# A change to a kernel

A Trainium2 kernel in raw Bass. Each change is traced through the code before it is run; then its result is given, and at the end why.

## The inputs

From the reference program:

~~~python
kernel_name = 'mk_adj_resnorm_d2_adj_r2_d1f286'
~~~

The reference program's inputs, by name, type and shape:

~~~text
x: float32 [128, 64, 256]
adj: bool [128, 64, 64]
L0_gnn_Wq: float32 [256, 256]
L0_gnn_bq: float32 [256]
L0_gnn_Wk: float32 [256, 256]
L0_gnn_bk: float32 [256]
L0_gnn_Wv: float32 [256, 256]
L0_gnn_bv: float32 [256]
L0_gnn_Wo: float32 [256, 256]
L0_gnn_bo: float32 [256]
L1_gnn_W: float32 [4, 256, 256]
L1_gnn_bW: float32 [4, 256]
L1_gnn_attn: float32 [4, 256, 256]
L1_gnn_A_w: float32 [256, 1024]
L1_gnn_fc_w: float32 [256, 256]
L1_gnn_g1_w: float32 [256, 256]
L1_gnn_g2_w: float32 [256, 256]
L1_gnn_gbias: float32 [256]
~~~

## The kernel

This version passes the check below. Parts that the changes do not touch are left out, as marked.

~~~python
import numpy as np
import concourse.bass as bass
from concourse import mybir
from contextlib import ExitStack
F32 = mybir.dt.float32
F32R = mybir.dt.float32r
BF16 = mybir.dt.bfloat16
U8 = mybir.dt.uint8
ACT = mybir.ActivationFunctionType
ALU = mybir.AluOpType
AX = mybir.AxisListType
GRAPHS, S, D = 128, 64, 256
P = 128
HEADS, HD = 8, 32
H2 = 4
NG = 8
NP = NG // 2
TOK = NG * S
GROUPS = GRAPHS // NG
DC = D // P
JB = HEADS // 2
KC = H2 * DC
# ... lines 23 to 25 left out
BANKS = 4
# ... lines 27 to 33 left out
def stage_kernel(nc, x, xT, adjS, adjT, masks, eye, wq, bq, wk, bk, wv, bv, wo, bo,
                 Wn, WT, bWrow, attn, AwT, fcn, fcT, g1T, g2T, gb, out):
    ctx = ExitStack()
    with ctx:
        def sem(name):
            return ctx.enter_context(nc.semaphore(name))
        place = [0]
        def at(name, shape, dt, offset):
            return nc.alloc_sbuf_tensor_at(name, shape, dt, offset=offset)
# ... lines 43 to 52 left out
        def sb(name, shape, dt=F32):
            return at(name, shape, dt, region(size(shape, dt)))
# ... lines 55 to 64 left out
        r_bias = sb("r_bias", [P, KC])
# ... lines 66 to 68 left out
        gb_all = sb("gb_all", [P, D])
        ident = sb("ident", [P, P])
        identb = sb("identb", [P, P], BF16)
        mask_static = sb("mask_static", [P, JB - 1, S], BF16)
        eye2 = sb("eye2", [P, S])
        half = sb("half", [P, NP])
        r_x, r_qk, r_S, r_PT = region(8192), region(8192), region(8192), region(8192)
        r_T, r_Wh, r_gate, r_s = region(32768), region(16384), region(8192), region(8192)
        x_hi = at("x_hi", [P, DC, TOK], F32R, r_x)
        x_lo = at("x_lo", [P, DC, TOK], F32R, r_x + 4096)
        qT = at("qT", [P, DC, TOK], F32, r_qk)
        kT = at("kT", [P, DC, TOK], F32, r_qk + 4096)
        Abuf = at("Abuf", [P, NP, H2, P], F32, r_qk)
        probs = at("probs", [P, JB, TOK], F32, r_S)
        at_hi = at("at_hi", [P, DC, TOK], F32R, r_S)
        at_lo = at("at_lo", [P, DC, TOK], F32R, r_S + 4096)
        haT_hi = at("haT_hi", [P, DC, TOK], F32R, r_S)
        haT_lo = at("haT_lo", [P, DC, TOK], F32R, r_S + 4096)
# ... lines 87 to 94 stand in the diff
        gate = at("gate", [P, NP, 2 * D], F32, r_gate)
        s_all = at("s_all", [P, H2, TOK], F32, r_s)
        ha = at("ha", [P, NP, D], F32, r_s)
        res = at("res", [P, NP, D], F32, r_s + 4096)
        v = sb("v", [P, NP, D])
        y = sb("y", [P, NP, D])
        h = sb("h", [P, NP, D])
        hT_hi, hT_lo = pair("hT", [P, DC, TOK])
# ... lines 103 to 109 stand in the diff
        mv1 = sb("mv1", [P, NP, 2])
        rstd1 = sb("rstd1", [P, NP])
        stats2 = sb("stats2", [P, NP, 6])
        mv2 = sb("mv2", [P, NP, 2])
        rstd2 = sb("rstd2", [P, NP])
        W_nat = at("W_nat", [P, DC, H2, D + 1], F32, r_T)
        attn_nat = at("attn_nat", [P, DC, H2, D], F32, r_T + 8256)
        M1 = at("M1", [P, DC, H2, D + 1], F32, r_T + 16448)
        fc_nat = at("fc_nat", [P, DC, D], F32, r_T + 24704)
        g1_raw = at("g1_raw", [P, DC, D], F32, r_T + 26752)
        b_diag = at("b_diag", [P, DC, H2, P], F32, r_s)
        u_cols = at("u_cols", [P, DC, P], F32, r_T + 28800)
        raw_q, raw_k, raw_v, raw_o = (at(n, [P, DC, D], F32, r_S + 2048 * i)
                                      for i, n in enumerate(("raw_q", "raw_k", "raw_v", "raw_o")))
        raw_W = at("raw_W", [P, DC, H2 * D], F32, r_Wh)
        raw_A = at("raw_A", [P, KC, D], F32, r_Wh + 8192)
        raw_fc = at("raw_fc", [P, DC, D], F32, r_gate)
        raw_g2 = at("raw_g2", [P, DC, D], F32, r_gate + 2048)
        raw_m = at("raw_m", [P, JB - 1, S], F32, r_gate + 4096)
        assert base + place[0] <= nc.sbuf_usable_end, (base, place[0], nc.sbuf_usable_end)
        bankA = [ctx.enter_context(nc.psum_tensor(f"bankA{b}", [P, 512], F32)) for b in range(BANKS)]
        bankB = [ctx.enter_context(nc.psum_tensor(f"bankB{b}", [P, 512], F32)) for b in range(BANKS)]
        fullA, takenA, fullB, takenB = ([sem(f"{n}{b}") for b in range(BANKS)]
                                        for n in ("fullA", "takenA", "fullB", "takenB"))
        early_in = [sem(f"early_in{n}") for n in range(4)]
        nat_in, late_in, const_in, gate_in, rows_in = (
            sem(n) for n in ("nat_in", "late_in", "const_in", "gate_in", "rows_in"))
        xT_in, x_in, adjS_in, adjT_in, stored = (sem(n) for n in ("xT_in", "x_in", "adjS_in", "adjT_in", "stored"))
        early_hi, late_hi, weights_ready, zeroed, prod_full, prod_read, b_placed, consts_ready = (
            sem(n) for n in ("early_hi", "late_hi", "weights_ready", "zeroed", "prod_full", "prod_read",
                             "b_placed", "consts_ready"))
        M1_ready, G_hi, FF_hi, U_placed, U_hi = (sem(n) for n in ("M1_ready", "G_hi", "FF_hi", "U_placed", "U_hi"))
        x_hi_ready, x_ready, or_ready, mask_ready, xb_ready = (
            sem(n) for n in ("x_hi_ready", "x_ready", "or_ready", "mask_ready", "xb_ready"))
        max_ready, exp_ready, sum_ready, den_ready, probs_ready = (
            sem(n) for n in ("max_ready", "exp_ready", "sum_ready", "den_ready", "probs_ready"))
# ... lines 146 to 154 stand in the diff
                             "rstd2_ready", "out_ready"))
        def spot(tiles, name):
            n = tiles.index(name)
            return n % BANKS, n // BANKS, len(tiles[n % BANKS::BANKS])
        def before(which, name, g):
            b, u, n = spot(TILES[which], name)
            if name in ("hT0", "hT1"):
                if isinstance(g, int) and g == GROUPS - 1:
                    return b, n * GROUPS
                g = g + 1
            return b, g * n + u
# ... lines 166 to 169 left out
        def bank_of(which, name):
            return BANK[which][spot(TILES[which], name)[0]]
        def claim(pe, which, name, g):
            b, count = before(which, name, g)
            if not isinstance(count, int) or count > 0:
                pe.wait_ge(TAKEN[which][b], count)
            return BANK[which][b]
        def filled(ins, which, name):
            ins.then_inc(FULL[which][spot(TILES[which], name)[0]], 1)
        def await_tile(eng, which, name, g):
            b, count = before(which, name, g)
            eng.wait_ge(FULL[which][b], count + 1)
            return BANK[which][b]
        def take(ins, which, name):
            ins.then_inc(TAKEN[which][spot(TILES[which], name)[0]], 1)
        def await_taken(eng, which, name, g):
            b, count = before(which, name, g)
            eng.wait_ge(TAKEN[which][b], count + 1)
        def steps(A, B, more, run):
            for stage, step in (("AB", "T and score"), ("B", "T"), ("L", "norm"), ("B", "s"), ("AB", "softmax"),
# ... lines 190 to 193 left out
                if (stage, step) not in run:
                    continue
                if stage == "AB":
                    run[stage, step](A, B)
                    continue
                g = {"A": A, "B": B, "N": A + 1 if more else None, "S": 0 if B is None and more else None,
                     "L": None if B is None or (isinstance(B, int) and B == 0) else B - 1}[stage]
                if g is not None:
                    run[stage, step](g)
        def whole(eng, run):
            for first in (("N", "x"), ("N", "qk"), ("setup", "g1 fc"), ("N", "v")):
                if first in run:
                    run[first](0)
            steps(0, None, True, run)
            steps(1, 0, True, run)
            with eng.Fori(2, GROUPS - 1) as i:
# ... lines 210 to 218 stand in the diff
            eng.sem_inc(passed, 1)
        def of_graph(t, c, b):
            return t[:, c, :].rearrange("p (q b s) -> p q b s", q=NP, b=2)[:, :, b, :]
        block = ctx.enter_context(nc.Block())
        @block.sync
        def _(sp):
            def load(dst, src, s):
                sp.dma_start(dst, src).then_inc(s, 16)
            def xT_load(g):
                load(x_raw[:], xT[bass.ds(g, 1)].rearrange("o p c t -> (o p) c t"), xT_in)
            def adjS_load(g):
                for half_ in range(2):
                    load(adjS_u8[half_ * S:half_ * S + S], adjS[bass.ds(g, 1)].rearrange("o s b t -> (o s) b t"), adjS_in)
            def x_load(g):
                load(y[:], x[bass.ds(g, 1)].rearrange("o p t d -> t (o p) d"), x_in)
            load(raw_q[:], wq, early_in[0])
            xT_load(0)
            load(raw_k[:], wk, early_in[1])
            for dst, src in ((bias_q, bq), (bias_k, bk), (bias_v, bv), (ident, eye)):
                load(dst[:], src, const_in)
            load(raw_m[:], masks, const_in)
            for half_ in range(2):
                load(eye2[half_ * S:half_ * S + S], eye[0:S, 0:S], const_in)
            load(fc_nat[:], fcn, gate_in)
            load(g1_raw[:], g1T, gate_in)
            load(raw_v[:], wv, early_in[2])
            adjS_load(0)
            load(raw_o[:], wo, early_in[3])
            load(W_nat[:], Wn, nat_in)
            load(attn_nat[:], attn, nat_in)
            x_load(0)
            for dst, src, n in ((bo_all, bo, D), (bW_all, bWrow, H2 * D), (gb_all, gb, D)):
                load(dst[:], src.to_broadcast([P, n]), rows_in)
            load(raw_W[:], WT, late_in)
            load(raw_A[:], AwT, late_in)
            load(raw_fc[:], fcT, late_in)
# ... lines 255 to 267 stand in the diff
                        await_taken(sp, "A", f"attn{c}{b}", g - 1)
                carried(sp)
                xT_load(g)
                sp.wait_ge(or_ready, g)
                carried(sp)
                adjS_load(g)
            def x_next(g):
                sp.wait_ge(h_ready, g * NP)
                carried(sp)
                x_load(g)
            def store(g):
                sp.wait_ge(out_ready, g * NP + NP)
                carried(sp)
                sp.dma_start(out[bass.ds(g, 1)].rearrange("o p t d -> t (o p) d"), res[:]).then_inc(stored, 16)
            def turn(A, B, more):
                if B is not None:
# ... lines 284 to 296 left out
            sp.wait_ge(stored, 16 * GROUPS)
        @block.tensor
        def _(pe):
# ... lines 300 to 303 left out
            def dense(out, terms):
                for n, (a, b, asel, bsel) in enumerate(terms):
                    ins = product(out, a, b, asel, bsel, n == 0, n == len(terms) - 1)
                return ins
            def M1_products(g):
                pe.wait_ge(nat_in, 16 * 2)
                for n in range(H2 * DC):
# ... lines 311 to 313 left out
                    for oc in range(DC):
                        ins = pe.matmul(bankB[n % BANKS][:, 0:D + 1], attn_nat[:, oc, hh, pc * P:pc * P + P],
                                        W_nat[:, oc, hh, :], start=oc == 0, stop=oc == DC - 1)
                    ins.then_inc(prod_full, 1)
            def G_products(g):
                pe.wait_ge(M1_ready, H2 * DC)
                for n in range(H2 * DC):
                    hh, dc = n // DC, n % DC
                    if n >= BANKS:
                        pe.wait_ge(prod_read, n - BANKS + 1)
                    for pc in range(DC):
                        ins = pe.matmul(bankB[n % BANKS][:, 0:D + 1], M1[:, pc, hh, dc * P:dc * P + P],
                                        W_nat[:, pc, hh, :], start=pc == 0, stop=pc == DC - 1)
                    ins.then_inc(prod_full, 1)
            def r_products(g):
                pe.wait_ge(prod_read, H2 * DC)
                for n in range(KC):
                    for pc in range(DC):
                        ins = pe.matmul(bankB[0][:, n:n + 1], W_nat[:, pc, n // DC, (n % DC) * P:(n % DC) * P + P],
                                        M1[:, pc, n // DC, D:D + 1], start=pc == 0, stop=pc == DC - 1)
                ins.then_inc(prod_full, 1)
                pe.wait_ge(b_placed, H2)
                for n in range(H2 * DC):
                    ins = pe.matmul(bankB[1][:, 0:1], b_diag[:, n % DC, n // DC, :], M1[:, n % DC, n // DC, D:D + 1],
                                    start=n == 0, stop=n == H2 * DC - 1)
                ins.then_inc(prod_full, 1)
            end = filled
# ... lines 341 to 350 left out
            def values(g):
                if isinstance(g, int) and g == 0:
                    pe.wait_ge(weights_ready, 3)
                for t2 in range(2):
                    claim(pe, "A", f"v{t2}", g)
                    for q in range(2):
                        p = 2 * t2 + q
                        ins = dense(bank_of("A", f"v{t2}")[:, q * D:q * D + D], [
# ... lines 359 to 361 left out
            def mask_scores(g):
# ... lines 363 to 370 left out
                for n in ("q0", "q1", "k0", "k1"):
                    await_taken(pe, "A", n, g)
            def scores(g, graphs):
                for b in graphs:
                    for c in range(DC):
                        for j in range(JB):
                            rows = slice(HD * j, HD * j + HD)
                            ins = pe.matmul(bank_of("A", f"score{j}")[c * S:c * S + S, b * S:b * S + S],
# ... lines 379 to 382 left out
            def probs_T(g):
                for j in range(JB):
                    pe.wait_ge(probs_ready, g * JB + (j + 1))
                    claim(pe, "A", f"probT{j}", g)
                    for p in range(NP):
                        ins = pe.transpose(bank_of("A", f"probT{j}")[:, p * P:p * P + P], probs[:, j, p * P:p * P + P], ident[:])
                    end(ins, "A", f"probT{j}")
            def attention(g):
                for j in range(JB):
                    await_taken(pe, "A", f"probT{j}", g)
                for t2 in range(2):
                    await_taken(pe, "A", f"v{t2}", g)
                for c in range(DC):
# ... lines 396 to 398 left out
                    for p in range(NP):
                        for j in range(JB):
                            for b in range(2):
                                ins = pe.matmul(bank_of("A", f"attn{c}{b}")[HD * j:HD * j + HD, p * S:p * S + S],
# ... lines 403 to 406 left out
            def project(g):
                if isinstance(g, int) and g == 0:
                    pe.wait_ge(weights_ready, 4)
                for c in range(DC):
                    for b in range(2):
                        await_taken(pe, "A", f"attn{c}{b}", g)
                for t2 in range(2):
                    claim(pe, "A", f"y{t2}", g)
                    for q in range(2):
                        p = 2 * t2 + q
                        ins = dense(bank_of("A", f"y{t2}")[:, q * D:q * D + D], [
# ... lines 418 to 420 left out
            def transposed(src, which, names):
                for c in range(DC):
                    claim(pe, which, names[c], names[2])
                    for p in range(NP):
                        ins = pe.transpose(bank_of(which, names[c])[:, p * P:p * P + P], src[:, p, c * P:c * P + P], ident[:])
                    end(ins, which, names[c])
            def gate_weights(g):
                pe.wait_ge(gate_in, 16 * 2)
                for c in range(DC):
                    bank = claim(pe, "A", f"hT{c}", -1)
                    for oc in range(DC):
                        ins = pe.matmul(bank[:, 0:D], fc_nat[:, oc, c * P:c * P + P], g1_raw[:, oc, :],
                                        start=oc == 0, stop=oc == DC - 1)
                    filled(ins, "A", f"hT{c}")
            def h_T(g):
                pe.wait_ge(h_ready, g * NP + NP)
                transposed(h, "A", ("hT0", "hT1", g))
            SCORES_FROM = KC // 2
            def s_rows(g):
                if isinstance(g, int) and g == 0:
                    pe.wait_ge(prod_read, H2 * DC + 2)
                    pe.wait_ge(weights_ready, 9)
                for c in range(DC):
                    await_taken(pe, "A", f"hT{c}", g)
                claim(pe, "B", "s", g)
# ... lines 446 to 452 stand in the diff
                    for k in range(DC)]), "B", f"T{n}")
            def T_and_scores(A, B):
                if B is not None:
# ... lines 456 to 462 stand in the diff
                        at = (n - SCORES_FROM) * NG // (KC - SCORES_FROM)
                        scores(A, range(at, (n + 1 - SCORES_FROM) * NG // (KC - SCORES_FROM)))
            def W_h(g):
                for p in range(NP):
                    for name, w, off in (("WhL", Wt, 0), ("WhR", Wt, 2 * D), ("gate", FF, 0)):
                        claim(pe, "B", f"{name}{p}", g)
                        end(dense(bank_of("B", f"{name}{p}")[:], [
                            ((hT_hi, hT_lo), w, lambda t, k=k: t[:, k, p * P:p * P + P],
                             lambda t, k=k: t[:, k, off:off + 2 * D]) for k in range(DC)]), "B", f"{name}{p}")
# ... lines 472 to 486 stand in the diff
                        ins = pe.matmul(bank_of("B", f"cat{n}")[:, p * P:p * P + P], Wh[:, p, n * P:n * P + P],
                                        Abuf[:, p, n // DC, :], start=True, stop=True)
                    end(ins, "B", f"cat{n}")
            def h_a(g):
                for t2 in range(2):
                    claim(pe, "B", f"ha{t2}", g)
                    for q in range(2):
                        p = 2 * t2 + q
                        for k in range(KC):
                            if p == 0:
                                await_taken(pe, "B", f"cat{k}", g)
                            ins = product(bank_of("B", f"ha{t2}")[:, q * D:q * D + D], (cat_hi, cat_lo), Aw,
                                          lambda t: t[:, k, p * P:p * P + P], lambda t: t[:, k, :], k == 0, k == KC - 1)
                    end(ins, "B", f"ha{t2}")
            def ha_T(g):
                for t2 in range(2):
                    await_taken(pe, "B", f"ha{t2}", g)
                transposed(ha, "B", ("haT0", "haT1", g))
            def gate_z(g):
                for c in range(DC):
                    await_taken(pe, "B", f"haT{c}", g)
                for t2 in range(2):
                    claim(pe, "B", f"z{t2}", g)
                    for q in range(2):
                        p = 2 * t2 + q
                        ins = dense(bank_of("B", f"z{t2}")[:, q * D:q * D + D], [
# ... lines 513 to 521 left out
        def _(act):
# ... lines 523 to 538 left out
            def qk(g):
                for n, dst, bias in (("q", qT, bias_q), ("k", kT, bias_k)):
                    for c in range(DC):
                        bank = await_tile(act, "A", f"{n}{c}", g)
                        take(act.activation(dst[:, c, :], bank[:], ACT.Identity, bias=bias[:, c:c + 1]),
                             "A", f"{n}{c}")
            def values(g):
                for t2 in range(2):
                    bank = await_tile(act, "A", f"v{t2}", g)
                    take(act.activation(v[:, 2 * t2:2 * t2 + 2, :], bank[:].rearrange("p (q d) -> p q d", q=2),
                                        ACT.Copy), "A", f"v{t2}")
            def exps(g):
                for j in range(JB):
                    await_taken(act, "A", f"score{j}", g)
                    act.activation(probs[:, j, :], probs[:, j, :], ACT.Exp, scale=SCALE).then_inc(exp_ready, 1)
            def probs_T(g):
                for j in range(JB):
                    bank = await_tile(act, "A", f"probT{j}", g)
                    take(act.activation(PT[:, j, :, :], bank[:].rearrange("p (q s) -> p q s", q=NP), ACT.Copy),
                         "A", f"probT{j}")
            def attention(g):
                for c in range(DC):
                    for b in range(2):
                        bank = await_tile(act, "A", f"attn{c}{b}", g)
                        act.activation(of_graph(at_hi, c, b), bank[:, 0:NP * S].rearrange("p (q s) -> p q s", q=NP),
                                       ACT.Identity, bias=bias_v[:, c:c + 1]).then_inc(at_hi_ready, 1)
            def h_T(g):
                for c in range(DC):
                    bank = await_tile(act, "A", f"hT{c}", g)
                    act.activation(hT_hi[:, c, :], bank[:], ACT.Copy).then_inc(hT_hi_ready, 1)
            def T_and_s(g):
                bank = await_tile(act, "B", "s", g)
                if not isinstance(g, int) or g > 0:
                    act.wait_ge(s_ready, g * H2)
# ... lines 573 to 580 stand in the diff
                for p in range(NP):
                    bank = await_tile(act, "B", f"gate{p}", g)
                    take(act.activation(gate[:, p, :], bank[:], ACT.Copy), "B", f"gate{p}")
# ... lines 584 to 590 stand in the diff
                    act.activation(cat_hi[:, n, :], bank[:], ACT.Relu).then_inc(cat_hi_ready, 1)
            def h_a(g):
                for t2 in range(2):
                    bank = await_tile(act, "B", f"ha{t2}", g)
                    take(act.activation(ha[:, 2 * t2:2 * t2 + 2, :], bank[:].rearrange("p (q d) -> p q d", q=2),
                                        ACT.Copy), "B", f"ha{t2}")
            def ha_T(g):
                for c in range(DC):
                    bank = await_tile(act, "B", f"haT{c}", g)
                    act.activation(haT_hi[:, c, :], bank[:], ACT.Copy).then_inc(haT_hi_ready, 1)
            def gate_z(g):
                for t2 in range(2):
                    await_taken(act, "B", f"z{t2}", g)
                    part = gate[:, 2 * t2:2 * t2 + 2, D:2 * D]
                    act.activation(part, part, ACT.Tanh, scale=0.5).then_inc(gate_tanh, 1)
# ... lines 606 to 625 left out
        def _(dve):
            def mask(g):
# ... lines 628 to 642 left out
            def G_low(g):
                for n in range(H2 * DC):
# ... lines 645 to 648 left out
                    dve.tensor_tensor(G[1][:, dc, part], bankB[n % BANKS][:, 0:D], G[0][:, dc, part].bitcast(F32),
                                      ALU.subtract).then_inc(prod_read, 1)
# ... lines 651 to 654 left out
            def late(g):
                dve.wait_ge(prod_full, 2 * H2 * DC + 1)
                dve.tensor_copy(r_bias[:], bankB[0][:, 0:KC]).then_inc(prod_read, 1)
                dve.wait_ge(prod_full, 2 * H2 * DC + 2)
                dve.tensor_copy(s0[:], bankB[1][:, 0:1]).then_inc(prod_read, 1)
                for n, (w, raw) in enumerate(((Wt, raw_W), (Aw, raw_A), (FF, raw_fc), (G2, raw_g2))):
                    dve.wait_ge(late_hi, n + 1)
                    hi, lo = (t[:, :, 0:D] if w is FF else t[:] for t in w)
                    dve.tensor_tensor(lo, raw[:], hi.bitcast(F32), ALU.subtract).then_inc(weights_ready, 1)
                dve.wait_ge(rows_in, 16 * 3)
            def low(out, bank, hi, which, name, bias=0.0, op=ALU.add):
                take(dve.scalar_tensor_tensor(out=out, in0=bank, scalar=bias, in1=hi.bitcast(F32), op0=op,
                                              op1=ALU.subtract), which, name)
            def gate_weights(g):
                for c in range(DC):
                    bank = await_tile(dve, "A", f"hT{c}", -1)
                    hi, lo = (t[:, c, D:2 * D] for t in FF)
# ... lines 672 to 699 stand in the diff
                    view = bank[:].rearrange("p (b t) -> p b t", b=NG)
                    dve.tensor_reduce(mx[:, j, :], view, AX.X, ALU.max).then_inc(max_ready, 1)
                    dve.wait_ge(max_ready, A * JB + (j + 1))
                    take(dve.tensor_tensor(probs[:, j, :].rearrange("p (b t) -> p b t", b=NG), view,
                                           mx[:, j, :].unsqueeze(2).to_broadcast([P, NG, S]), ALU.subtract),
                         "A", f"score{j}")
                def total(j):
                    dve.wait_ge(exp_ready, A * JB + (j + 1))
                    dve.tensor_reduce(den[:, j, :], probs[:, j, :].rearrange("p (b t) -> p b t", b=NG), AX.X,
                                      ALU.add).then_inc(sum_ready, 1)
                    dve.wait_ge(sum_ready, A * JB + (j + 1))
                    dve.reciprocal(den[:, j, :], den[:, j, :]).then_inc(den_ready, 1)
                def Wh_out(p):
                    for name, dst, bias in (("WhL", Wh[:, p, 0:2 * D], bW_all[:, 0:2 * D]),
                                            ("WhR", Wh[:, p, 2 * D:4 * D], bW_all[:, 2 * D:4 * D])):
                        bank = await_tile(dve, "B", f"{name}{p}", B)
                        take(dve.tensor_tensor(dst, bank[:], bias, ALU.add), "B", f"{name}{p}")
                for f, n in ((shift, 0), (shift, 1), (Wh_out, 0), (shift, 2), (total, 0), (shift, 3),
                             (Wh_out, 1), (total, 1), (total, 2), (Wh_out, 2), (total, 3), (Wh_out, 3)):
                    if (B if f is Wh_out else A) is not None:
                        f(n)
# ... lines 721 to 734 stand in the diff
            def attention(g):
                for c in range(DC):
                    for b in range(2):
                        dve.wait_ge(at_hi_ready, g * 4 + (2 * c + b + 1))
                        bank = bank_of("A", f"attn{c}{b}")[:, 0:NP * S].rearrange("p (q s) -> p q s", q=NP)
                        low(of_graph(at_lo, c, b), bank, of_graph(at_hi, c, b), "A", f"attn{c}{b}", bias_v[:, c:c + 1])
            def cat_low(g):
                for n in range(KC):
                    dve.wait_ge(cat_hi_ready, g * KC + (n + 1))
                    low(cat_lo[:, n, :], bank_of("B", f"cat{n}")[:], cat_hi[:, n, :], "B", f"cat{n}", 0.0, ALU.max)
            def moments(g, src, stats, mv, stats_sem, mv_sem):
                for p in range(NP):
                    dve.bn_stats(stats[:, p, :], src[:, p, :]).then_inc(stats_sem, 1)
                dve.wait_ge(stats_sem, g * NP + NP)
                carried(dve)
                for p in range(NP):
                    dve.bn_aggr(mv[:, p, :], stats[:, p, :]).then_inc(mv_sem, 1)
            def residual(g):
                dve.wait_ge(xb_ready, g + 1)
                for t2 in range(2):
                    bank = await_tile(dve, "A", f"y{t2}", g)
# ... lines 756 to 758 left out
                for t2 in range(2):
                    await_taken(dve, "A", f"y{t2}", g)
                moments(g, y, stats1, mv1, stats1_ready, mv1_ready)
            def normed(g, dst, src, mv, rstd, rstd_sem, done_sem):
                dve.wait_ge(rstd_sem, g + 1)
                for p in range(NP):
                    dve.tensor_scalar(dst[:, p, :], src[:, p, :], mv[:, p, 0:1], rstd[:, p:p + 1], ALU.subtract,
                                      ALU.mult).then_inc(done_sem, 1)
            def h_a(g):
                for t2 in range(2):
                    part = slice(2 * t2, 2 * t2 + 2)
                    await_taken(dve, "B", f"ha{t2}", g)
                    dve.tensor_tensor(res[:, part, :], h[:, part, :], ha[:, part, :], ALU.add).then_inc(g_ready, 1)
                    dve.tensor_tensor(gate[:, part, 0:D], gate[:, part, 0:D], ha[:, part, :], ALU.subtract) \
                       .then_inc(g_ready, 1)
            def h_T(g):
                if not isinstance(g, int) or g > 0:
                    dve.wait_ge(g_ready, g * 4)
# ... lines 777 to 780 left out
            def ha_T(g):
                for c in range(DC):
                    dve.wait_ge(haT_hi_ready, g * DC + (c + 1))
                    low(haT_lo[:, c, :], bank_of("B", f"haT{c}")[:], haT_hi[:, c, :], "B", f"haT{c}")
            def gate_z(g):
                dve.wait_ge(gate_biased, g + 1)
                for t2 in range(2):
                    bank = await_tile(dve, "B", f"z{t2}", g)
                    part = gate[:, 2 * t2:2 * t2 + 2, D:2 * D]
                    take(dve.tensor_tensor(part, bank[:].rearrange("p (q d) -> p q d", q=2), part, ALU.add),
                         "B", f"z{t2}")
            def gated(g, t2):
                part = slice(2 * t2, 2 * t2 + 2)
                dve.wait_ge(gate_tanh, g * 2 + (t2 + 1))
                if t2 == 0:
                    dve.wait_ge(g_ready, g * 4 + 4)
                dve.scalar_tensor_tensor(out=gate[:, part, 0:D], in0=gate[:, part, D:2 * D], scalar=1.0,
                                         in1=gate[:, part, 0:D], op0=ALU.add, op1=ALU.mult).then_inc(e_ready, 1)
                dve.wait_ge(e_ready, g * 2 + (t2 + 1))
                dve.scalar_tensor_tensor(out=res[:, part, :], in0=gate[:, part, 0:D], scalar=0.5,
                                         in1=res[:, part, :], op0=ALU.mult, op1=ALU.add).then_inc(res_ready, 1)
                dve.wait_ge(res_ready, g * 2 + (t2 + 1))
            def norm(g):
                for t2 in range(2):
                    gated(g, t2)
                moments(g, res, stats2, mv2, stats2_ready, mv2_ready)
# ... lines 807 to 826 stand in the diff
                    pool.wait_ge(stored, g * 16)
                for hh in range(H2):
                    carried(pool)
                    pool.partition_broadcast(s_all[:, hh, :], s_row[32 * hh:32 * hh + 1, :]).then_inc(s_ready, 1)
                    pool.wait_ge(s_ready, g * H2 + (hh + 1))
            def probs_scaled(g):
                if isinstance(g, int) and g == 0:
                    pool.wait_ge(rows_in, 16 * 3)
                pool.wait_ge(x_in, g * 16 + 16)
                pool.tensor_tensor(y[:], y[:], bo_all[:, 0:D].unsqueeze(1).to_broadcast([P, NP, D]), ALU.add) \
                    .then_inc(xb_ready, 1)
                for j in range(JB):
                    pool.wait_ge(den_ready, g * JB + (j + 1))
                    view = probs[:, j, :].rearrange("p (b t) -> p b t", b=NG)
                    pool.tensor_tensor(view, view, den[:, j, :].unsqueeze(2).to_broadcast([P, NG, S]), ALU.mult) \
                        .then_inc(probs_ready, 1)
            def root(g, mv, rstd, mv_sem, var_sem, rstd_sem):
                pool.wait_ge(mv_sem, g * NP + NP)
                carried(pool)
                pool.tensor_scalar(rstd[:], mv[:, :, 1], EPS, None, ALU.add).then_inc(var_sem, 1)
                pool.wait_ge(var_sem, g + 1)
                pool.tensor_tensor(rstd[:], rstd[:], half[:], ALU.pow).then_inc(rstd_sem, 1)
            def gate_bias(g):
                if isinstance(g, int) and g == 0:
                    pool.wait_ge(rows_in, 16 * 3)
                for p in range(NP):
                    await_taken(pool, "B", f"gate{p}", g)
# ... lines 854 to 860 stand in the diff
    import concourse.bacc as _bacc
    from concourse.bass_utils import run_bass_kernel_spmd as _run
    a = {k: np.asarray(t) for k, t in inputs.items()}
    x, adj = a["x"], a["adj"]
    def by_chunk(w):
        return w.reshape(-1, P, w.shape[-1]).transpose(1, 0, 2)
    def heads_first(w):
        return w.reshape(JB, 2, HD, -1).transpose(1, 0, 2, 3).reshape(D, -1)
    sq = np.arange(S)
    r, f = sq // 8, sq % 8
    dr, df = np.abs(r[:, None] - r[None]), np.abs(f[:, None] - f[None])
    diag = np.eye(S, dtype=bool)
    static = [df == 0, dr == 0, (r[:, None] - f[:, None]) == (r - f)[None], (r[:, None] + f[:, None]) == (r + f)[None],
              ((dr == 2) & (df == 1)) | ((dr == 1) & (df == 2)) | diag, (dr <= 1) & (df <= 1)]
    masks = np.where(np.stack(static), 0.0, -NEG).astype(np.float32)
    masks = masks.reshape(JB - 1, 2, S, S).transpose(1, 2, 0, 3).reshape(P, JB - 1, S)
    W, bW = a["L1_gnn_W"], a["L1_gnn_bW"]
    arrays = {
# ... lines 879 to 885 stand in the diff
        "wk": by_chunk(heads_first(a["L0_gnn_Wk"]).T), "bk": heads_first(a["L0_gnn_bk"]).reshape(DC, P).T,
        "wv": by_chunk(heads_first(a["L0_gnn_Wv"]).T), "bv": heads_first(a["L0_gnn_bv"]).reshape(DC, P).T,
        "wo": by_chunk(heads_first(a["L0_gnn_Wo"].T)), "bo": a["L0_gnn_bo"].reshape(1, D),
        "Wn": np.concatenate([W, bW[:, :, None]], axis=2).reshape(H2, DC, P, D + 1).transpose(2, 1, 0, 3),
        "WT": by_chunk(W.transpose(2, 0, 1).reshape(D, H2 * D)),
        "bWrow": bW.reshape(1, H2 * D),
        "attn": a["L1_gnn_attn"].reshape(H2, DC, P, D).transpose(2, 1, 0, 3),
        "AwT": by_chunk(a["L1_gnn_A_w"].T),
        "fcn": by_chunk(a["L1_gnn_fc_w"]),
        "fcT": by_chunk(a["L1_gnn_fc_w"].T),
        "g1T": by_chunk(a["L1_gnn_g1_w"].T),
        "g2T": by_chunk(a["L1_gnn_g2_w"].T),
        "gb": a["L1_gnn_gbias"].reshape(1, D),
# ... lines 899 to 907 left out
~~~

## The check

Each version is built for the chip and then run in the instruction-level simulator with its race detector on. The run must end, and the outputs must be finite and agree with the reference within bounds. A version can fail by a data race, a semaphore race, a deadlock, NaN or inf, wrong values, a read of memory that it has not written, or a refusal by the build. The simulator fills memory that was never written with NaN and refuses most reads of bytes that still belong to an earlier tile.

## Change 1, to the kernel above

~~~diff
--- before.py
+++ after.py
@@ -87,8 +87,9 @@
         PT = at("PT", [P, JB, NP, P], F32, r_PT)
         x_raw = at("x_raw", [P, DC, TOK], F32, r_PT)
         s_row = at("s_row", [P, TOK], F32, r_PT + 4096)
-        T_hi = at("T_hi", [P, DC, H2, TOK], F32R, r_T)
-        T_lo = at("T_lo", [P, DC, H2, TOK], F32R, r_T + 16384)
+        T = at("T", [P, DC, H2, TOK], F32, r_T + 16384)
+        hT = at("hT", [P, DC, TOK], F32, r_T)
+        edges = at("edges", [P, NP, H2, S], F32, r_T + 4096)
         cat_hi = at("cat_hi", [P, KC, TOK], F32R, r_T)
         cat_lo = at("cat_lo", [P, KC, TOK], F32R, r_T + 16384)
         Wh = at("Wh", [P, NP, H2 * D], F32, r_Wh)
@@ -103,7 +104,7 @@
         adjS_u8 = sb("adjS_u8", [P, NG, S], U8)
         adj_or = sb("adj_or", [P, NG, S], BF16)
         mask_dyn = adj_or
-        adjT_u8 = sb("adjT_u8", [P, NP, P], U8)
+        adjT_u8 = sb("adjT_u8", [P, NP, S], U8)
         mx = sb("mx", [P, JB, NG])
         den = sb("den", [P, JB, NG])
         stats1 = sb("stats1", [P, NP, 6])
@@ -146,9 +147,9 @@
         at_hi_ready, stats1_ready, mv1_ready, var1_ready, rstd1_ready, h_ready, hT_hi_ready = (
             sem(n) for n in ("at_hi_ready", "stats1_ready", "mv1_ready", "var1_ready", "rstd1_ready",
                              "h_ready", "hT_hi_ready"))
-        edges_zeroed, gate_biased = sem("edges_zeroed"), sem("gate_biased")
-        s_ready, T_hi_ready, tanh_ready, A_ready, cat_hi_ready, haT_hi_ready, g_ready, gate_tanh = (
-            sem(n) for n in ("s_ready", "T_hi_ready", "tanh_ready", "A_ready", "cat_hi_ready",
+        A_zeroed, gate_biased = sem("A_zeroed"), sem("gate_biased")
+        s_ready, hT_ready, tanh_ready, A_ready, cat_hi_ready, haT_hi_ready, g_ready, gate_tanh = (
+            sem(n) for n in ("s_ready", "hT_ready", "tanh_ready", "A_ready", "cat_hi_ready",
                              "haT_hi_ready", "g_ready", "gate_tanh"))
         e_ready, res_ready, stats2_ready, mv2_ready, var2_ready, rstd2_ready, out_ready = (
             sem(n) for n in ("e_ready", "res_ready", "stats2_ready", "mv2_ready", "var2_ready",
@@ -210,9 +211,8 @@
                 steps(i, i - 1, True, run)
             steps(GROUPS - 1, GROUPS - 2, False, run)
             steps(None, GROUPS - 1, False, run)
-            for last in (("L", "norm"), ("last", "norm")):
-                if last in run:
-                    run[last](GROUPS - 1)
+            if ("L", "norm") in run:
+                run["L", "norm"](GROUPS - 1)
         CONSTS = 7
         passed = sem("passed")
         def carried(eng):
@@ -255,13 +255,9 @@
             load(raw_g2[:], g2T, late_in)
             def adjT_load(g):
                 if not isinstance(g, int) or g > 0:
-                    sp.wait_ge(A_ready, g * NP)
+                    sp.wait_ge(A_ready, g * NP * 2)
                     carried(sp)
-                else:
-                    sp.wait_ge(edges_zeroed, 1)
-                for b in range(2):
-                    load(adjT_u8[b * S:b * S + S, :, b * S:b * S + S],
-                         adjT[bass.ds(g, 1), :, b].rearrange("o m p n -> (o m) p n"), adjT_in)
+                load(adjT_u8[:], adjT[bass.ds(g, 1)].rearrange("o m p n -> (o m) p n"), adjT_in)
             def next_loads(g):
                 for c in range(DC):
                     for b in range(2):
@@ -446,7 +442,7 @@
                 end(dense(bank_of("B", "s")[:], [
                     (U, (hT_hi, hT_lo), lambda t, k=k: t[:, k, :], lambda t, k=k: t[:, k, :])
                     for k in range(DC)]), "B", "s")
-            def T(g, n):
+            def T_tile(g, n):
                 claim(pe, "B", f"T{n}", g)
                 end(dense(bank_of("B", f"T{n}")[:], [
                     (G, (hT_hi, hT_lo), lambda t, k=k: t[:, k, n * P:n * P + P], lambda t, k=k: t[:, k, :])
@@ -456,7 +452,7 @@
                     s_rows(B)
                 for n in range(KC):
                     if B is not None:
-                        T(B, n)
+                        T_tile(B, n)
                     if A is not None and n == SCORES_FROM:
                         mask_scores(A)
                     if A is not None and n >= SCORES_FROM:
@@ -472,15 +468,20 @@
             def adj_scores(g):
                 for n in range(KC - BANKS, KC):
                     await_taken(pe, "B", f"T{n}", g)
+                pe.wait_ge(hT_ready, g + 1)
                 for p in range(NP):
-                    claim(pe, "B", f"adjscore{p}", g)
-                    end(dense(bank_of("B", f"adjscore{p}")[:].rearrange("p (h n) -> p h n", h=H2), [
-                        ((hT_hi, hT_lo), (T_hi, T_lo), lambda t, k=k: t[:, k, p * P:p * P + P],
-                         lambda t, k=k: t[:, k, :, p * P:p * P + P]) for k in range(DC)]), "B", f"adjscore{p}")
+                    bank = claim(pe, "B", f"adjscore{p}", g)
+                    for k in range(DC):
+                        for b in range(2):
+                            graph = slice(p * P + b * S, p * P + b * S + S)
+                            ins = pe.matmul(bank[b * S:b * S + S, 0:H2 * S].rearrange("p (h n) -> p h n", h=H2),
+                                            hT[:, k, graph], T[:, k, :, graph], start=k == 0, stop=k == DC - 1)
+                    end(ins, "B", f"adjscore{p}")
             def cat(g):
                 for name in ("WhL2", "WhR2", "WhL3", "WhR3"):
                     await_taken(pe, "B", name, g)
-                pe.wait_ge(A_ready, g * NP + NP)
+                pe.wait_ge(A_ready, g * NP * 2 + NP * 2)
+                pe.wait_ge(A_zeroed, 2 * g if isinstance(g, int) and g == GROUPS - 1 else g * 2 + 2)
                 for n in range(KC):
                     claim(pe, "B", f"cat{n}", g)
                     for p in range(NP):
@@ -573,8 +574,8 @@
                 take(act.activation(s_row[:], bank[:], ACT.Identity, bias=s0[:, 0:1]), "B", "s")
                 for n in range(KC):
                     bank = await_tile(act, "B", f"T{n}", g)
-                    act.activation(T_hi[:, n % DC, n // DC, :], bank[:], ACT.Identity, bias=r_bias[:, n:n + 1]) \
-                       .then_inc(T_hi_ready, 1)
+                    take(act.activation(T[:, n % DC, n // DC, :], bank[:], ACT.Identity, bias=r_bias[:, n:n + 1]),
+                         "B", f"T{n}")
             def W_h(g):
                 if not isinstance(g, int) or g > 0:
                     act.wait_ge(res_ready, g * 2)
@@ -584,7 +585,7 @@
             def adj_scores(g):
                 for p in range(NP):
                     await_taken(act, "B", f"adjscore{p}", g)
-                    act.activation(Abuf[:, p, :, :], Abuf[:, p, :, :], ACT.Tanh).then_inc(tanh_ready, 1)
+                    act.activation(edges[:, p, :, :], edges[:, p, :, :], ACT.Tanh).then_inc(tanh_ready, 1)
             def cat(g):
                 for n in range(KC):
                     bank = await_tile(act, "B", f"cat{n}", g)
@@ -672,28 +673,6 @@
                     dve.tensor_copy(hi, bank[:, 0:D]).then_inc(FF_hi, 1)
                     dve.wait_ge(FF_hi, c + 1)
                     low(lo, bank[:, 0:D], hi, "A", f"hT{c}")
-            def T_low(g, n):
-                dve.wait_ge(T_hi_ready, g * KC + (n + 1))
-                low(T_lo[:, n % DC, n // DC, :], bank_of("B", f"T{n}")[:], T_hi[:, n % DC, n // DC, :], "B",
-                    f"T{n}", r_bias[:, n:n + 1])
-            def T_and_norm(A, B):
-                if B is not None:
-                    last = None if isinstance(B, int) and B == 0 else B - 1
-                    T_low(B, 0)
-                    if last is not None:
-                        gated(last, 0)
-                    T_low(B, 1)
-                    if last is not None:
-                        gated(last, 1)
-                    T_low(B, 2)
-                    if last is not None:
-                        moments(last, res, stats2, mv2, stats2_ready, mv2_ready)
-                    T_low(B, 3)
-                    T_low(B, 4)
-                    if last is not None:
-                        normed(last, res, res, mv2, rstd2, rstd2_ready, out_ready)
-                    for n in range(5, KC):
-                        T_low(B, n)
             def softmax_and_Wh(A, B):
                 def shift(j):
                     bank = await_tile(dve, "A", f"score{j}", A)
@@ -721,14 +700,21 @@
             def adj_scores(g):
                 def masked(p):
                     dve.wait_ge(tanh_ready, g * NP + (p + 1))
-                    dve.tensor_tensor(Abuf[:, p, :, :], Abuf[:, p, :, :],
-                                      adjT_u8[:, p:p + 1, :].to_broadcast([P, H2, P]), ALU.mult).then_inc(A_ready, 1)
+                    for b in range(2):
+                        rows = slice(b * S, b * S + S)
+                        dve.tensor_tensor(Abuf[rows, p, :, rows], edges[rows, p, :, :],
+                                          adjT_u8[rows, p:p + 1, :].to_broadcast([S, H2, S]), ALU.mult) \
+                           .then_inc(A_ready, 1)
                 dve.wait_ge(s_ready, g * H2 + H2)
-                dve.wait_ge(adjT_in, g * 32 + 32)
+                dve.wait_ge(adjT_in, g * 16 + 16)
                 for p in range(NP):
                     bank = await_tile(dve, "B", f"adjscore{p}", g)
-                    take(dve.tensor_tensor(Abuf[:, p, :, :], bank[:].rearrange("p (h n) -> p h n", h=H2),
-                                           s_all[:, :, p * P:p * P + P], ALU.add), "B", f"adjscore{p}")
+                    for b in range(2):
+                        rows = slice(b * S, b * S + S)
+                        ins = dve.tensor_tensor(edges[rows, p, :, :],
+                                                bank[rows, 0:H2 * S].rearrange("p (h n) -> p h n", h=H2),
+                                                s_all[rows, :, p * P + b * S:p * P + b * S + S], ALU.add)
+                    take(ins, "B", f"adjscore{p}")
                     if p > 0:
                         masked(p - 1)
                 masked(NP - 1)
@@ -807,20 +793,36 @@
                 normed(g, res, res, mv2, rstd2, rstd2_ready, out_ready)
             whole(dve, {("setup", "g1 fc"): gate_weights, ("S", "M1"): b_layout, ("S", "G"): G_low,
                         ("S", "r"): late,
-                        ("last", "norm"): norm, ("N", "x"): mask, ("AB", "T and score"): T_and_norm, ("AB", "softmax"): softmax_and_Wh,
+                        ("L", "norm"): norm, ("N", "x"): mask, ("AB", "softmax"): softmax_and_Wh,
                         ("B", "adjscore"): adj_scores, ("A", "attn"): attention, ("B", "cat"): cat_low,
                         ("A", "y"): residual, ("B", "ha"): h_a, ("A", "hT"): h_T, ("B", "haT"): ha_T,
                         ("B", "z"): gate_z})
         @block.gpsimd
         def _(pool):
             pool.memset(half[:], -0.5).then_inc(consts_ready, 1)
-            pool.memset(adjT_u8[:], 0.0).then_inc(edges_zeroed, 1)
             def x_low(g):
                 pool.wait_ge(x_hi_ready, g + 1)
                 pool.tensor_tensor(x_lo[:], x_raw[:], x_hi[:].bitcast(F32), ALU.subtract).then_inc(x_ready, 1)
                 pool.wait_ge(or_ready, g + 1)
                 carried(pool)
                 pool.tensor_scalar(adj_or[:], adj_or[:], NEG, -NEG, ALU.mult, ALU.add).then_inc(mask_ready, 1)
+            def hT_whole(g):
+                for c in range(DC):
+                    await_taken(pool, "A", f"hT{c}", g)
+                if isinstance(g, int) and g == 0:
+                    pool.wait_ge(prod_read, H2 * DC + 2)
+                else:
+                    await_tile(pool, "B", "ha1", g - 1)
+                    carried(pool)
+                pool.tensor_tensor(hT[:], hT_hi[:].bitcast(F32), hT_lo[:].bitcast(F32), ALU.add).then_inc(hT_ready, 1)
+            def A_zeros(A, B):
+                if A is not None and B is not None:
+                    for j in range(JB):
+                        await_tile(pool, "A", f"score{j}", A)
+                    for b in range(2):
+                        carried(pool)
+                        pool.memset(Abuf[b * S:b * S + S, :, :, (1 - b) * S:(2 - b) * S], 0.0).then_inc(A_zeroed, 1)
+                        pool.wait_ge(A_zeroed, B * 2 + (b + 1))
             def s_spread(g):
                 await_taken(pool, "B", "s", g)
                 if not isinstance(g, int) or g > 0:
@@ -854,7 +856,8 @@
                 part = gate[:, :, D:2 * D]
                 pool.tensor_tensor(part, part, gb_all[:].unsqueeze(1).to_broadcast([P, NP, D]), ALU.add) \
                     .then_inc(gate_biased, 1)
-            whole(pool, {("B", "cat"): gate_bias,("N", "x"): x_low, ("B", "s"): s_spread, ("A", "score"): probs_scaled,
+            whole(pool, {("B", "cat"): gate_bias,("N", "x"): x_low, ("B", "T"): hT_whole, ("B", "s"): s_spread,
+                         ("AB", "softmax"): A_zeros, ("A", "score"): probs_scaled,
                          ("A", "y"): lambda g: root(g, mv1, rstd1, mv1_ready, var1_ready, rstd1_ready),
                          ("L", "norm"): lambda g: root(g, mv2, rstd2, mv2_ready, var2_ready, rstd2_ready)})
 def kernel(**inputs):
@@ -879,7 +882,7 @@
         "x": x.reshape(GROUPS, NP, P, D),
         "xT": x.reshape(GROUPS, TOK, DC, P).transpose(0, 3, 2, 1),
         "adjS": adj.reshape(GROUPS, NG, S, S).transpose(0, 2, 1, 3),
-        "adjT": adj.reshape(GROUPS, NP, 2, S, S).transpose(0, 4, 2, 1, 3),
+        "adjT": adj.reshape(GROUPS, NP, 2, S, S).transpose(0, 2, 4, 1, 3).reshape(GROUPS, P, NP, S),
         "masks": masks,
         "eye": np.eye(P, dtype=np.float32),
         "wq": by_chunk(heads_first(a["L0_gnn_Wq"]).T), "bq": heads_first(a["L0_gnn_bq"]).reshape(DC, P).T,
~~~

### Trace

1. The diff in order.
   - SBUF map: `T_hi`/`T_lo` become `T` (F32, r_T+16384), `hT` (r_T) and `edges` (r_T+4096).
   - `adjT_u8` shrinks to [P, NP, S].
   - Semaphores: `edges_zeroed` becomes `A_zeroed`, `T_hi_ready` becomes `hT_ready`.
   - `whole`: the ("last","norm") entry goes.
   - SP: one adjT DMA per group, count A_ready g*8.
   - PE: `T` becomes `T_tile`; `adj_scores` uses plain fp32 matmuls per graph; `cat` waits on A_ready and A_zeroed.
   - ACT: T is written and taken by ACT; Tanh runs on `edges`.
   - DVE: `T_low` and `T_and_norm` go, `norm` runs at ("L","norm"); `adj_scores` works per half of the partitions.
   - Pool: the adjT memset goes, `hT_whole` and `A_zeros` come.
   - Host: adjT layout.

2. Sizes. `T` is 2·4·512·4 = 16384 bytes, so it ends at r_T+32768, the region's end. `hT` is 2·512·4 = 4096; `edges` is 4·4·64·4 = 4096. `cat_hi` (16384) covers hT and edges, `cat_lo` covers T. Nothing grows.

3. Can ACT's T(g) land on `cat_lo`(g-1) while PE reads it? `T_and_s` starts with `await_tile(act, "B", "s", g)`. PE issues s(g) after h_a(g-1) of the previous step, and matmuls complete in program order as the Trainium skill's TensorE page states. h_a itself awaited the takes of every cat tile, so the DVE writes are behind it too.
   - For g=0 the same bytes held M1, fc_nat, g1_raw and u_cols. `s_rows` waits `prod_read` ≥ 10 and `weights_ready` ≥ 9 before s. The u_cols lines are left out, but U must be complete for s.

4. Does `hT_whole` overwrite live `cat_hi`? For g>0 it does `await_tile(pool, "B", "ha1", g - 1)`: the last h_a product is done, and cat_hi's DVE readers came before it through the cat takes. For g=0, W_nat occupied r_T..+8224; `prod_read` ≥ 10 comes after both r products were evacuated, so W_nat's M1, G and r products are over.
   - Its inputs: `await_taken` on hT0, hT1 of g is DVE's `low` on hT_lo, itself behind hT_hi. Both exist.
   - Can ACT rewrite hT_hi for g+1 while Pool still reads g? PE's `adj_scores(g)` waits `hT_ready` ≥ g+1, and the step table has adjscore before the hT transposes in a step. Those transposes fill the tile ACT waits on, so the rewrite is behind the Pool read.

5. `edges`. DVE writes it after the adjscore(g) fill, hence after h_a(g-1). Two DVE instructions write rows 0:64 and 64:128, and only the second carries the take. Is the first finished when the take fires? The Trainium skill's PSUM page calls the VectorE queue strict FIFO, with updates firing on completion; the two are equal in size and go through one pipe. ACT's Tanh and PE's next claim of the bank rest on this. It is the weaker link, but an older instruction of the same pipe does not outlast a younger one.
   - Next: ACT increments tanh_ready, DVE `masked` reads edges into Abuf. ACT's cat_hi(g) write waits on a cat tile, and PE's `cat` waits A_ready ≥ 8g+8, so all reads of edges are over.

6. PE adjscore. M=64, K=128, output at partition 0 or 64. Order: k0b0 start, k0b1 start, k1b0, k1b1. Does the second start clear the first group's bits? The skill's PSUM page gives the zero region as bank × written quadrants: b0 has quadrants 0 and 1, b1 has 2 and 3, so the groups are independent. Columns 0:256 of both halves are written, and DVE reads just those. Both operands are F32. The T operands are ready: PE awaits the takes of T4 to T7 and ACT takes in order, so T0 to T7 stand.

7. Abuf zeros. Abuf shares bytes with qT and kT. `A_zeros(A,B)` awaits all four score(A) fills, so PE has read qT and kT. The memset writes rows of half b, columns of half 1-b; DVE writes the diagonal blocks. They are disjoint.
   - DVE's diagonal writes follow `shift`, which awaited the same score tiles when A exists.
   - Counts: first call A=1, B=0 gives A_zeroed 2, and cat(0) waits 2. Middle, B=7: 16 against 16. Last call A=15, B=14: 30 against 30. For g=15 A is None, there is no memset, and cat waits 2·15 = 30.
   - Are the zeros still there for g=15? `steps(GROUPS - 1, GROUPS - 2, False)` has N=None, so no q or k is written after the zeros of B=14. They remain, and only the diagonals are rewritten. That rewrite must follow cat(14)'s reads: DVE awaits adjscore(15) fills, later on PE.
   - For the other groups q,k(A+1) overwrite Abuf only behind a PE fill. The exact slot of ("N","qk") is in left-out lines, but Abuf's span from adjscore to cat already excluded it there, and the new span begins at the score fill, just before.

8. adjT. Host order (g, b, m, p, n) reshaped to (g, 128, p, n): partition b·64+m, matching rows of half b. Masked multiplies `edges[rows,p]` by `adjT_u8[rows,p]`; one DMA gives 16 per group, awaited as 16g+16. The whole tile is loaded, so no memset is needed. Reloading waits A_ready 8g, two increments per p: 8 per group. The counts agree.

9. The removed DVE block held gated, moments and normed for B-1. ("L","norm") now runs `norm(B-1)`: L is 0..14 through the steps, and 15 by the closing call. ("last","norm") would have been the 15 case, so no group is done twice.
   - Deadlock? Pool order is hT_whole(B), root(B-1), s_spread(B). hT_whole needs only the previous step's work. DVE norm needs root, then out_ready lets SP store, and s_spread waits `stored`. T tiles are freed by ACT alone. ACT `W_h` waits res_ready 2g, met by norm earlier in the step. No cycle appears; SP's `turn` is partly left out, yet its out_ready comes no later than before.

10. Bank accounting. Each T tile had one take on DVE; it has one on ACT now. Adjscore has one fill and one take. `hT` tile counts use the special case: g=15 gives n·16, the same as (g+1)·n with position 0.

11. Operand rules. Pool touches only SBUF. DVE's adjscore add has one PSUM input; masked has two SBUF inputs starting in the same quadrant. The rename to `T_tile` avoids the function hiding the tensor `T`.

12. Weighing. No printed line leaves an access unordered or a count short. The riskiest new access is Pool's write of hT over cat_hi, closed by `await_tile(pool, "B", "ha1", g - 1)`; next come the Abuf zeros for the last group, closed by the 2·g wait, and the edges take on the second instruction only. Left-out lines (setup, the step order) keep some doubt. The forecast is a pass.

Verdict before the run: it passes the check (chance of passing: 79 in 100).

### Result

The version passed the check.

## Why change 1 passed

A near version failed with a data race:

~~~text
RaceCondition: Serialization hazard (Pool instruction with Q7 core 0 writing SBUF partitions 64-79 then Pool instruction with Q7 core 4 writing SBUF partitions 64-79): the earlier instruction is Pool instruction #25 and engine Pool is only synchronized with Pool instructions through #23 when the current instruction issues; two Q7 cores both reading, or both writing, the same 16 SBUF partitions at the same time can corrupt data and hang the Pool engine (seen on trn2 hardware). Make the Pool engine wait for the earlier instruction's completion before it issues the current one.
Earlier instruction:
[cut]
~~~

From that version to this one:

~~~diff
--- before.py
+++ after.py
@@ -820,7 +820,8 @@
                     for j in range(JB):
                         await_tile(pool, "A", f"score{j}", A)
-                    carried(pool)
                     for b in range(2):
+                        carried(pool)
                         pool.memset(Abuf[b * S:b * S + S, :, :, (1 - b) * S:(2 - b) * S], 0.0).then_inc(A_zeroed, 1)
+                        pool.wait_ge(A_zeroed, B * 2 + (b + 1))
             def s_spread(g):
                 await_taken(pool, "B", "s", g)
~~~

The most fragile place is the pair of Pool memsets in `A_zeros`. The b=1 memset starts at partition 64, and the Q7 cores are counted from the start partition, so core 0 writes partitions 64-79. A Pool instruction over all 128 partitions from partition 0 puts core 4 on those same partitions. The Trainium skill's GPSIMD page says consecutive Pool instructions are no barrier between Q7 cores, and the message names two cores writing the same 16 partitions as a hazard.

The near version had no wait on `A_zeroed` behind the memsets. Its message gives exactly core 0 then core 4 on 64-79, with Pool synchronized only through #23 while the earlier instruction is #25. The listing of the two instructions is cut. #25 is the b=1 memset, since no other printed Pool instruction writes from partition 64; the later one is likely the next listed Pool compute, the `y[:]` add in `probs_scaled`.

This version keeps it right with `pool.wait_ge(A_zeroed, B * 2 + (b + 1))` after each memset. At B=0 the waits are 1 and 2, at B=14 they are 29 and 30, so the b=1 memset is complete before anything later issues on Pool. The added wait is the line that names the completion.

The trace in hindsight. No printed false count found. Step 3's list of what held `T`'s bytes at g=0 is short by one: `attn_nat` runs from r_T+8256 to r_T+16448, so its last 64 bytes are `T`'s first. Its only printed reader, `M1_products`, lies before the products that `prod_read` ≥ 10 covers, so the step's conclusion stands. The forecast held, but no step decided this risk: step 7 checked bytes and counts of the zeros against PE, DVE and ACT, and step 11 said only "Pool touches only SBUF"; neither mapped the Q7 cores of a memset that starts at partition 64, nor quoted the wait behind it. Step 12 ranked hT first instead.

Step 4's "the step table has adjscore before the hT transposes" and step 9's "no later than before" rest on the step table and `turn`, partly left out. Step 5's claim that an older DVE instruction "does not outlast a younger one" rests on the PSUM page, which calls the VectorE queue strict FIFO. The pass settles these for the simulator's check only, not for the chip.

To carry over. When a change adds Pool instructions that start at a partition other than 0, map each Q7 core from the start partition and check that a wait or an explicit drain on Pool stands behind them before an instruction puts another core on those partitions, where both read or both write them.
